# A change to a kernel

A Trainium2 kernel in raw Bass. Each change is traced through the code before it is run; then its result is given, and at the end why.

## The inputs

From the reference program:

~~~python
kernel_name = 'mk_gnn_resnorm_d4_gnn_r32_5e09a2'
~~~

The reference program's inputs, by name, type and shape:

~~~text
x: float32 [3125, 128]
src: int32 [50000]
dst: int32 [50000]
edge_attr_128: float32 [50000, 128]
L0_gnn_u: float32 [1, 64]
L0_gnn_W1a: float32 [256, 256]
L0_gnn_b1a: float32 [256]
L0_gnn_W1b: float32 [256, 256]
L0_gnn_b1b: float32 [256]
L0_gnn_W2a: float32 [384, 256]
L0_gnn_b2a: float32 [256]
L0_gnn_W2b: float32 [256, 128]
L0_gnn_b2b: float32 [128]
L1_gnn_W1: float32 [128, 128]
L1_gnn_att_src1: float32 [4, 32]
L1_gnn_att_dst1: float32 [4, 32]
L1_gnn_b1: float32 [128]
L1_gnn_W2: float32 [128, 128]
L1_gnn_att_src2: float32 [1, 128]
L1_gnn_att_dst2: float32 [1, 128]
L1_gnn_b2: float32 [128]
L2_gnn_Ws0: float32 [128, 256]
L2_gnn_Wn0: float32 [128, 256]
L2_gnn_b0: float32 [256]
L2_gnn_Ws1: float32 [256, 256]
L2_gnn_Wn1: float32 [256, 256]
L2_gnn_b1: float32 [256]
L2_gnn_Ws2: float32 [256, 128]
L2_gnn_Wn2: float32 [256, 128]
L2_gnn_b2: float32 [128]
L3_gnn_mlp_w: float32 [128, 128]
L3_gnn_mlp_b: float32 [128]
L3_gnn_scale: float32 [128]
~~~

## The kernel

This version passes the check below. Parts that the changes do not touch are left out, as marked.

~~~python
from contextlib import ExitStack
import concourse.bass as bass
from concourse import mybir
F32 = mybir.dt.float32
BF16 = mybir.dt.bfloat16
I32 = mybir.dt.int32
ALU = mybir.AluOpType
ACT = mybir.ActivationFunctionType
AX_X = mybir.AxisListType.X
P = 128
N_NODES, N_EDGES, D = 3125, 50000, 128
NB = -(-N_EDGES // P)
NT = 26
NODES = NT * P
S = NB + NT - 1
G = 4
PAIRS = 4
UNROLL = 4
NG = S // G
CH = 98
NCH = 4
BCH = S // 4
# ... lines 23 to 32 stand in the diff
           "mlpT": (1, 128), "b2a": (1, 2), "sb0": (1, 2), "sb1": (1, 2)}
BIAS_ROWS = {"sb2": 128, "mlp_b": 128}
SPREAD_ROWS = {"b1a": 256, "b2b": 128, "gb1": 128, "gb2": 128, "scale": 128}
def offsets(sizes):
    at, out = 0, {}
# ... lines 38 to 44 left out
PASSES = ["mlp", "gat1", "gat2", "sage0", "sage1", "sage2", "pool"]
ROW = {"mlp": 256, "gat1": D + HEADS, "gat2": D + 1, "sage0": 128, "sage1": 256, "sage2": 128, "pool": 128}
# ... lines 47 to 54 stand in the diff
RING = 4
TABLE_PARTS = 4
NPACK = -(-NT // 4)
TERMS = (384, 448)
def fills_read(upto, who):
# ... lines 60 to 66 stand in the diff
        def sem(name):
            return ctx.enter_context(nc.semaphore(name))
        table = {k: nc.dram_tensor(f"table_{k}", (NODES, ROW[k]), F32, kind="Internal").ap() for k in PASSES}
# ... lines 70 to 80 stand in the diff
        r_sb = sb("r_sb", [P, R_COLS])
        ident = sb("ident", [P, P])
        ones = sb("ones", [P, P])
        iota_i = sb("iota_i", [P, S], I32)
        iota = sb("iota", [P, S])
        part_i = sb("part_i", [P, 1], I32)
        part = sb("part", [P, 1])
        src_idx = sb("src_idx", [P, S + 2 * G], I32)
        dst_rel = sb("dst_rel", [P, S])
# ... lines 90 to 95 stand in the diff
        gcat = {"gat1": sb("gcat1", [P, D + 2 * HEADS]), "gat2": sb("gcat2", [P, D + 2])}
        att_block = sb("att_block", [P, 2 * HEADS])
        head_mask = sb("head_mask", [P, HEADS])
        small = sb("small", [P, 8, NT * HEADS])
        stat = sb("stat", [P, 3, NT])
        inv_row = sb("inv_row", [P, NT])
        leaks = sb("leaks", [P, 2, 3, G * HEADS])
        idx_stage = sb("idx_stage", [P, PAIRS, 2 * G], I32)
        rows = sb("rows", [P, 2, G, 256])
        onehot = sb("onehot", [P, 2, G, P])
        ea_sb = sb("ea_sb", [P, 2, G, P])
        s_run = sb("s_run", [P, 2, G * P])
        w_run = sb("w_run", [P, 2, G * P])
        flat = big[:, :, :].rearrange("p a n -> p (a n)")
        def part_of_big(at, n):
            return flat[:, at:at + n]
        lo = 3 * NODES
# ... lines 113 to 138 left out
        row_b = part_of_big(8640, 4 * 2 * P // 2).bitcast(BF16).rearrange("p (q k e) -> p q k e", q=4, k=2)
        sum_T = big[:, 0:3, :]
        def sum_rows(k):
# ... lines 142 to 147 stand in the diff
        hp = y_flat[:, 2048:3072].rearrange("p (b n) -> p b n", b=2)
        hidden = h_sb[:, :, :].rearrange("p t f -> p (t f)")[:, 0:8 * COLS].rearrange("p (k u n) -> p k u n", k=2, u=4)
        flags = y_sb[0:1, :, :].rearrange("p t f -> p (t f)")
# ... lines 151 to 154 left out
        def weight(name, c, m0=0, m=None):
            n = WEIGHTS[name][1]
            at = W_AT[name] + c * n + m0
            return w_sb[:, at:at + (n - m0 if m is None else m)]
# ... lines 159 to 182 left out
        fill_done, read_by = sem("fill_done"), {"act": sem("read_by_act"), "dve": sem("read_by_dve")}
        table_written = sem("table_written")
        acc_zeroed = sem("acc_zeroed")
# ... lines 186 to 196 left out
        sums_scaled = sem("sums_scaled")
        edges_weighed, loops_weighed, loops_added, attended = (
            sem("edges_weighed"), sem("loops_weighed"), sem("loops_added"), sem("attended"))
# ... lines 200 to 209 stand in the diff
        edge_product, pre_ready, parts_ready, elu_ready = (
            sem("edge_product"), sem("pre_ready"), sem("parts_ready"), sem("elu_ready"))
# ... lines 212 to 220 left out
        def has(g, back=0):
            return not isinstance(g, int) or 0 <= g - back < NG
        def early(x, n):
            return isinstance(x, int) and x < n
        def slots(eng, slot, tail, head=2, tiles_of=None, ways=2):
            head = -(-head // UNROLL) * UNROLL
            def tiles(g, groups):
                if not tiles_of or not has(g, tiles_of[1]):
                    return [()] * groups
                values = step_values(tiles_of[0], tile_i, g - tiles_of[1], NT - 1, groups)
                return [(values[u * G:(u + 1) * G],) for u in range(groups)]
            for g in range(head):
                slot(g, g % ways, *tiles(g, 1)[0])
            with eng.Fori(head // UNROLL, NG // UNROLL) as i:
                values = tiles(i * UNROLL, UNROLL)
                for u in range(UNROLL):
                    slot(i * UNROLL + u, u % ways, *values[u])
            for g in range(NG, NG + tail):
                slot(g, g % ways, *tiles(g, 1)[0])
        def half(g, b):
            return g // 2 if isinstance(g, int) else (g - b) // 2
        def step_values(eng_type, ints, g, top, groups=1):
            return nc.values_load_multi_w_load_instructions(
# ... lines 244 to 256 stand in the diff
            sp.dma_start(edges_in[0:CH, :], edges_i).then_inc(edges_loaded, 16)
            sp.dma_start(xT[:, :], xT_in).then_inc(x_loaded, 16)
            def write_parts(to, rows_sb, per, ready):
                units = packs(per)
                for i in range(TABLE_PARTS):
                    lo, hi = (-(-len(units) * k // TABLE_PARTS) for k in (i, i + 1))
                    tiles = slice(units[lo][0], units[hi - 1][-1] + 1)
                    sp.wait_ge(*ready(hi - 1))
                    sp.dma_start(to[:, tiles, :], rows_sb[:, tiles, :]).then_inc(table_written, 16)
# ... lines 266 to 292 left out
                def slot(s, b):
                    if has(s, 1):
                        if not early(s, 3):
                            sp.wait_ge(rise_ready, n * NG + s - 2)
                        load_rows_of(neg_rows, neg_b, neg_loaded, s - 1, 1 - b)
                    if has(s):
                        if not heads:
                            load_ea(s, b, taken, n * NG)
                        else:
                            if not early(s, 2):
                                sp.wait_ge(rel_ready, n * NG + s - 1)
                            load_rows_of(rel_rows, rel_b, rel_loaded, s, b)
# ... lines 305 to 316 left out
            for u, tiles in enumerate(packs(4)):
                sp.wait_ge(x_ready, 3 * NPACK + u + 1)
# ... lines 319 to 323 left out
        @block.gpsimd
        def _(pool):
            pool.iota(iota_i[:, :], pattern=[[1, S]], base=0, channel_multiplier=0).then_inc(iotas_ready, 1)
# ... lines 327 to 335 stand in the diff
                def pair(p, par, peeled):
                    for b in range(2):
                        if not (peeled and p * 2 < n):
# ... lines 339 to 345 stand in the diff
                        for j in range(G):
                            pool.indirect_dma_start(
                                to[(2 * par + b) % n][:, j, 0:ROW[k]], None, table[k],
# ... lines 349 to 368 stand in the diff
            pe.wait_ge(below_ready, 1)
            for c in range(NCH):
                mm = pe.matmul(ps[0:NT - 1, 0, 0:1], below[0:CH, c, 0:NT - 1], ones[0:CH, 0:1],
# ... lines 372 to 376 left out
            def fill(name, u):
                n = FIRST_FILL[name] + u
                if n >= RING:
                    who = FILLS[n - RING][2]
                    pe.wait_ge(read_by[who], fills_read(n - RING + 1, who))
                return ps[:, n % RING, :]
            def row_products(name, per, width, terms, bias, wait_for=None):
                for u, tiles in enumerate(packs(per)):
                    bank = fill(name, u)
                    if wait_for:
                        wait_for(tiles)
                    for i, t in enumerate(tiles):
                        to = bank[:, i * width:(i + 1) * width]
                        for n, (act, w) in enumerate(terms):
                            mm = pe.matmul(to, act[:, pick(t)], w, start=(n == 0),
                                           stop=(n == len(terms) - 1 and bias is None))
                        if bias is not None:
                            mm = pe.matmul(to, ones[0:1, :], bias, start=False, stop=True)
                    mm.then_inc(fill_done, 1)
            def column_products(name, terms_of):
                for c in range(NCOL):
                    at = slice(c * COLS, (c + 1) * COLS)
                    for m in range(2):
                        bank = fill(name, 2 * c + m)
                        terms = terms_of(m)
                        for n, (w, act) in enumerate(terms):
                            mm = pe.matmul(bank[:, 0:COLS], w, act[:, at], start=(n == 0), stop=(n == len(terms) - 1))
                        mm.then_inc(fill_done, 1)
            def turn_rows(name, of, ready, before=0):
                for u, tiles in enumerate(packs(4)):
                    bank = fill(name, u)
                    pe.wait_ge(ready, before + u + 1)
                    for i, t in enumerate(tiles):
                        mm = pe.transpose(bank[:, i * P:(i + 1) * P], of(t), ident[:, :])
                    mm.then_inc(fill_done, 1)
# ... lines 412 to 472 left out
            for m in range(2):
                for u, tiles in enumerate(packs(4)):
                    bank = fill("mT", 7 * m + u)
# ... lines 476 to 478 left out
            for u, tiles in enumerate(packs(4)):
                bank = fill("flag", u)
                for i, t in enumerate(tiles):
                    mm = pe.transpose(bank[0:1, i * P:(i + 1) * P], mean[:, t, 2 * P:2 * P + 1], ident[:, :])
                mm.then_inc(fill_done, 1)
            pe.wait_ge(read_by["act"], fills_read(FIRST_FILL["hid0"], "act"))
# ... lines 485 to 488 left out
            def wait_for_hidden(tiles):
                pe.wait_ge(hid0_ready, 2 * -(-(tiles[-1] + 1) * P // COLS))
            row_products("out0", 4, D, [(big[:, 0, :], weight("W2b", 0)), (big[:, 1, :], weight("W2b", 1))], None,
                         wait_for_hidden)
# ... lines 493 to 504 stand in the diff
                width = SUMS[k]
                if heads:
                    pe.wait_ge(adst_ready, n + 1)
                def take(x, b):
                    pe.wait_ge(gathered[b], 16 * G * (loads_before(k) + half(x, b) + 1))
                    if not heads:
                        pe.wait_ge(ea_loaded[b], 16 * G * (NG // 2 + half(x, b) + 1))
                    if not early(x, 2):
                        pe.wait_ge(hp_ready, at + x - 1)
                    for j in range(G):
                        if heads:
                            mm = pe.transpose(ps[:, 2 + b, j * P:(j + 1) * P], rows[:, b, j, 0:D], ident[:, :])
                        else:
                            to = ps[:, b, j * P:(j + 1) * P]
# ... lines 519 to 575 left out
                def finish(x, b):
                    pe.wait_ge(turned_ready, at + x + 1)
# ... lines 578 to 584 stand in the diff
                def slot(s, b, tiles=None):
                    turn_both(s, b)
                    if has(s, 1):
                        take(s - 1, 1 - b)
                    if has(s, 1) and heads:
                        spread_logits(s - 1, 1 - b)
                    if has(s) and heads:
                        add_terms(s, b, tiles)
                    if has(s, 4):
                        finish(s - 4, b)
                slots(pe, slot, 4, head=6, tiles_of=(mybir.EngineType.PE, 0) if heads else None)
            pe.wait_ge(read_by["act"], fills_read(FIRST_FILL["gT"], "act"))
            softmax_pass("gat1")
            turn_rows("gT", lambda t: y_sb[:, t, :], g1_ready)
            pe.wait_ge(read_by["act"], fills_read(FIRST_FILL["h2"], "act"))
            row_products("h2", 3, D + 2, [(big[:, 3, :], gcat["gat2"][:, :])], None)
# ... lines 601 to 645 stand in the diff
            softmax_pass("pool")
            for u, tiles in enumerate(packs(4)):
                bank = fill("last", 2 * u)
# ... lines 649 to 651 left out
                mm.then_inc(fill_done, 1)
                bank = fill("last", 2 * u + 1)
                pe.wait_ge(read_by["act"], fills_read(FIRST_FILL["last"] + 2 * u + 1, "act"))
                for i, t in enumerate(tiles):
                    to = bank[:, i * D:(i + 1) * D]
                    pe.matmul(to, xT[:, pick(t)], weight("mlpT", 0), start=True, stop=False)
                    mm = pe.matmul(to, ones[0:1, :], bias_row("mlp_b"), start=False, stop=True)
                mm.then_inc(fill_done, 1)
        @block.scalar
        def _(act):
            links = [0]
            def link(ins):
                links[0] += 1
                ins.then_inc(act_link, 1)
                act.wait_ge(act_link, links[0])
# ... lines 667 to 672 stand in the diff
                n = FIRST_FILL[name] + u
                act.wait_ge(fill_done, n + 1)
                return ps[:, n % RING, :]
            def copy_rows(name, per, width, to, func=ACT.Copy):
                for u, tiles in enumerate(packs(per)):
                    bank = filled(name, u)[:, 0:len(tiles) * width].rearrange("p (t f) -> p t f", f=width)
                    act.activation(to[:, tiles[0]:tiles[-1] + 1, 0:width], bank, func).then_inc(read_by["act"], 1)
            def copy_turned(name, to):
                for u, tiles in enumerate(packs(4)):
                    bank = filled(name, u)
                    act.activation(to[:, tiles[0] * P:(tiles[-1] + 1) * P], bank[:, 0:len(tiles) * P], ACT.Copy)\
                       .then_inc(read_by["act"], 1)
# ... lines 685 to 729 left out
            for c in range(NCOL):
                for m in range(2):
                    u = 2 * c + m
                    bank = filled("hid0", u)
# ... lines 734 to 737 left out
                    act.activation(pos_node(u % 4), bank[:, 0:COLS], ACT.Relu, bias=weight("b2a", 0)[:, m:m + 1])\
                       .then_inc(read_by["act"], 1)
                    low_exp(u)
            def norm(n):
                for u in range(NPACK):
                    act.wait_ge(centered, (n - 1) * NPACK + u + 1)
                    at = pack_columns(u)
                    act.activation(spare[:, at], y_flat[:, at], ACT.Square).then_inc(squared, 1)
                act.wait_ge(var_ready, n)
                act.activation(stat[:, 1, :], stat[:, 2, :], ACT.Sqrt).then_inc(rooted, 1)
# ... lines 748 to 754 stand in the diff
                extra = 2 * heads if heads else D
                def make_logits(x, b):
# ... lines 757 to 763 left out
                def copy_turned_sums(x, b):
                    act.wait_ge(turn_done, at + x + 1)
                    if not early(x, 2):
                        act.wait_ge(summed, base[k] + x - 1)
# ... lines 768 to 780 left out
                def slot(s, b):
                    if has(s, 3):
                        square_distances(k, s - 3, 1 - b, last_rel)
                    if has(s, 4):
                        copy_turned_sums(s - 4, b)
                    if has(s, 1) and heads:
                        make_logits(s - 1, 1 - b)
                    if has(s, 3):
                        mark_edges(n, s - 3, 1 - b)
                    if has(s, 2):
                        exponentials(s - 2, b)
# ... lines 792 to 797 left out
            for step in range(NPACK + 1):
                if step < NPACK:
                    at = pack_columns(step)
                    act.wait_ge(attended, step + 1)
                    act.activation(spare[:, at], y_flat[:, at], ACT.Relu, scale=-1.0).then_inc(negative_ready, 1)
# ... lines 803 to 811 left out
            def relu_columns(name, bias, to):
                for c in range(NCOL):
                    for m in range(2):
# ... lines 815 to 821 stand in the diff
            norm(3)
            softmax_pass("pool")
            for u, tiles in enumerate(packs(4)):
                at = pack_columns(u)
                act.activation(xT[:, at], filled("last", 2 * u)[:, 0:len(tiles) * P], ACT.Copy).then_inc(read_by["act"], 1)
                act.activation(y_flat[:, at], filled("last", 2 * u + 1)[:, 0:len(tiles) * D], ACT.Relu)\
                   .then_inc(read_by["act"], 1)
            norm(4)
        @block.vector
        def _(dve):
            links = [0]
            def link(ins):
# ... lines 834 to 839 stand in the diff
            link(dve.tensor_copy(part[:, :], part_i[:, :]))
            link(dve.tensor_scalar(ident[:, :], iota[:, 0:P], part[:, 0:1], None, ALU.is_equal))
# ... lines 842 to 900 left out
            dve.tensor_copy(bc[:, :], filled("Wc", 2)[0:1, 0:256]).then_inc(read_by["dve"], 1)
            dve.tensor_copy(gcat["gat1"][:, D:D + 2 * HEADS], filled("att", 0)[:, 0:2 * HEADS])\
               .then_inc(read_by["dve"], 1)
            dve.tensor_copy(gcat["gat2"][:, D:D + 2], filled("att", 1)[:, 0:2]).then_inc(read_by["dve"], 1)
            dve.tensor_copy(gcat["gat1"][:, 0:D], weight("gW1", 0))
            link(dve.tensor_copy(gcat["gat2"][:, 0:D], weight("gW2", 0)))
            def zero(k, what):
                dve.memset(what, 0.0).then_inc(acc_zeroed, 1)
                dve.wait_ge(acc_zeroed, PASSES.index(k) + 1)
            def make_onehot(k, g, b, values):
                dve.tensor_tensor(onehot[:, b], iota[:, 0:P].unsqueeze(1).to_broadcast([P, G, P]),
                                  values[:, bass.ds(g * G, G)].unsqueeze(2).to_broadcast([P, G, P]),
                                  ALU.is_equal).then_inc(onehot_ready, 1)
# ... lines 914 to 920 stand in the diff
                return add
            def accumulate(k, g, tiles, bank_of, acc):
                add = adding(k, g, tiles, bank_of, acc)
                for j in range(G):
                    add(j)
            dve.wait_ge(rows_stored, 128)
            mean = sum_rows("mlp")
            dve.wait_ge(table_written, 16 * TABLE_PARTS)
            link(dve.memset(pos_part[:, :, :, 256:257], 1.0))
            def mlp_slot(g, b, tiles=None):
                if isinstance(g, int) and g == 3:
                    dve.wait_ge(acc_zeroed, 1)
                if has(g, 3):
                    dve.wait_ge(summed, g - 2)
                    add = adding("mlp", g - 3, tiles, lambda j: ps[:, 4 + j, 0:SUMS["mlp"]].unsqueeze(1),
                                 lambda t: mean[:, bass.ds(t, 1), :])
# ... lines 937 to 962 left out
            link(dve.tensor_tensor(mean, mean, inv_row[:, :].unsqueeze(2).to_broadcast([P, NT, SUMS["mlp"]]),
                                   ALU.mult))
# ... lines 965 to 979 left out
            def per_node(a):
                return a.unsqueeze(2).to_broadcast([P, a.shape[1], D])
            def of_pack(u):
                return slice(packs(4)[u][0], packs(4)[u][-1] + 1)
            def bank_rows(name, u):
                return filled(name, u)[:, 0:len(packs(4)[u]) * D].rearrange("p (t f) -> p t f", f=D)
# ... lines 986 to 1017 left out
                dve.tensor_tensor(y_sb[:, of_pack(u), :], bank_rows("out0", u), x_sb[:, of_pack(u), :], ALU.add)\
# ... lines 1019 to 1034 left out
            def softmax_pass(k):
# ... lines 1036 to 1106 left out
                def slot(s, b, tiles=None):
# ... lines 1108 to 1133 left out
                    if has(s, 3):
                        run_weights(s - 3, 1 - b)
                    add(3)
# ... lines 1137 to 1143 stand in the diff
                m = NT * heads
                def sm(i):
                    return small[:, i, 0:m].rearrange("p (t h) -> p t h", t=NT)
                total, top = acc[:, :, D:D + heads], acc[:, :, D + heads:D + 2 * heads]
# ... lines 1148 to 1164 left out
                first = n * NPACK
                def over(a, u):
# ... lines 1167 to 1175 left out
                def add_loop(u):
                    dve.wait_ge(edges_weighed, first + u + 1)
                    dve.wait_ge(loops_weighed, first + u + 1)
                    dve.tensor_tensor(y_sb[:, of_pack(u), :], y_sb[:, of_pack(u), :], loop[:, of_pack(u), :], ALU.add)\
                       .then_inc(loops_added, 1)
                def add_bias(u):
                    dve.wait_ge(loops_added, first + u + 1)
                    row = spread(bias).unsqueeze(1).to_broadcast([P, len(packs(4)[u]), D])
# ... lines 1184 to 1190 stand in the diff
                dve.tensor_scalar(y_sb[:, of_pack(u), :], y_sb[:, of_pack(u), :], 0.0, None, ALU.max)\
                   .then_inc(positive_ready, 1)
            def join_elu(u):
                dve.wait_ge(positive_ready, u + 1)
                dve.scalar_tensor_tensor(y_sb[:, of_pack(u), :],
                                         spare.rearrange("p (t f) -> p t f", t=NT)[:, of_pack(u), :], -1.0,
                                         y_sb[:, of_pack(u), :], ALU.add, ALU.add).then_inc(g1_ready, 1)
            in_packs(*attention_output("gat1", softmax_pass("gat1"), "gb1"), pause, pause, positive_side, join_elu)
            dve.wait_ge(read_by["act"], fills_read(FIRST_FILL["x2T"], "act"))
            split_terms("gat2")
            def join_attention(u):
                dve.wait_ge(attended, NPACK + u + 1)
# ... lines 1203 to 1253 stand in the diff
            def bound_totals(u):
                dve.tensor_scalar(totals(u), totals(u), 1.0, None, ALU.max).then_inc(totals_bounded, 1)
# ... lines 1256 to 1262 left out
            def scale_output(u):
                dve.wait_ge(read_by["act"], fills_read(FIRST_FILL["last"] + 2 * u + 2, "act"))
                row = spread("scale").unsqueeze(1).to_broadcast([P, len(packs(4)[u]), D])
                dve.tensor_tensor(y_sb[:, of_pack(u), :], y_sb[:, of_pack(u), :], row, ALU.mult).then_inc(y_half, 1)
            def add_both_residuals(u):
                dve.wait_ge(y_half, u + 1)
                dve.scalar_tensor_tensor(y_sb[:, of_pack(u), :], x_sb[:, of_pack(u), :], 2.0, y_sb[:, of_pack(u), :],
                                         ALU.mult, ALU.add).then_inc(y_made, 1)
            dve.wait_ge(table_written, 16 * 7 * TABLE_PARTS)
            norm(4, bound_totals, invert_totals, divide, pause, scale_output, add_both_residuals)
def lay_out(inputs):
    import numpy as np
    a = {k: np.asarray(v) for k, v in inputs.items()}
# ... lines 1276 to 1281 stand in the diff
    dst[-1] = -1
    tables = [src, dst[1:-1], dst[:-2], dst[2:]]
    edges_i = np.ascontiguousarray(np.stack(tables).reshape(4, NCH, CH, P).transpose(2, 0, 1, 3)).reshape(CH, -1)
    ea = np.zeros((NB * P, D), np.float32)
    ea[:N_EDGES] = a["edge_attr_128"]
    ea_blocks = np.ascontiguousarray(ea.reshape(NB, P, D).transpose(0, 2, 1))
    x_rows = np.zeros((NODES, D), np.float32)
# ... lines 1289 to 1301 left out
 "Ws0": a["L2_gnn_Ws0"], "Wn0": a["L2_gnn_Wn0"],
# ... lines 1303 to 1306 left out
    for name, (c, m) in WEIGHTS.items():
        cols.append(weights[name].reshape(c, P, m).transpose(1, 0, 2).reshape(P, c * m))
    bias = {"sb2": a["L2_gnn_b2"],
# ... lines 1310 to 1316 stand in the diff
    }
def kernel(**inputs):
# ... lines 1319 to 1330 left out
~~~

## The check

Each version is built for the chip and then run in the instruction-level simulator with its race detector on. The run must end, and the outputs must be finite and agree with the reference within bounds. A version can fail by a data race, a semaphore race, a deadlock, NaN or inf, wrong values, a read of memory that it has not written, or a refusal by the build. The simulator fills memory that was never written with NaN and refuses most reads of bytes that still belong to an earlier tile.

## Change 1, to the kernel above

~~~diff
--- before.py
+++ after.py
@@ -23,10 +23,15 @@
 COLS = 416
 NCOL = NODES // COLS
 PAD_NODE = NODES - 1
+RING_BLOCKS = 52
+RING_GROUPS = RING_BLOCKS // G
+NBG = -(-NB // G)
+LAG = -(-(G - 1 + NT) // G)
 NEG = -1.0e30
 EPS = 1e-5
 HEADS = 4
 assert NG % (2 * PAIRS) == 0 and NG % UNROLL == 0 and UNROLL % 2 == 0 and S % (2 * G) == 0 and NCH * CH >= NB and NCOL * COLS == NODES and S <= 512 and NT * P > N_NODES + 1
+assert RING_BLOCKS % G == 0 and RING_GROUPS > LAG + 1 and NB <= 8 * RING_BLOCKS
 WEIGHTS = {"W1a": (2, 256), "W1bT": (2, 256), "W2a": (3, 256), "W2b": (2, 128), "gW1": (1, 128), "gW2": (1, 128),
            "gW1T": (1, 128), "gW2T": (1, 128), "att1": (1, 2), "att2": (1, 2), "b1b": (1, 2),
            "Ws0": (1, 256), "Wn0": (1, 256), "Ws1": (2, 256), "Wn1": (2, 256), "Ws2": (2, 128), "Wn2": (2, 128),
@@ -47,8 +52,8 @@
 SUMS = {"mlp": 2 * P + 1, "gat1": D + 2 * HEADS, "gat2": D + 2, "sage0": P, "sage1": 2 * P, "sage2": P, "pool": 2 * D}
 SOFTMAX = {"gat1": (0, HEADS), "gat2": (1, 1), "pool": (2, 0)}
 STAGES = [("tab0", 13, "dve"), ("Wc", 3, "dve"), ("att", 2, "dve"), ("mT", 14, "act"), ("flag", 7, "act"),
-          ("hid0", 16, "act"), ("out0", 7, "dve"), ("x1T", 7, "act"), ("h1", 9, "act"), ("invT", 7, "act"),
-          ("gT", 7, "act"), ("h2", 9, "act"), ("x2T", 7, "act"), ("sh0", 16, "act"), ("p1", 13, "act"),
+          ("hid0", 16, "act"), ("out0", 7, "dve"), ("x1T", 7, "act"), ("h1", 9, "act"),
+          ("gT", 7, "act"), ("h2", 9, "act"), ("x2T", 7, "act"), ("aT", 7, "act"), ("sh0", 16, "act"), ("p1", 13, "act"),
           ("sh1", 16, "act"), ("p2", 7, "act"), ("out2", 7, "dve"), ("last", 14, "act")]
 FILLS = [(name, u, who) for name, n, who in STAGES for u in range(n)]
 FIRST_FILL = {name: [f[0] for f in FILLS].index(name) for name, _, _ in STAGES}
@@ -60,7 +65,17 @@
     return sum(f[2] == who for f in FILLS[:upto])
 def packs(per):
     return [list(range(a, min(a + per, NT))) for a in range(0, NT, per)]
-def program(nc, edges_i, ea_blocks, x_rows, xT_in, wpack, bpack, rpack, out):
+SAGE = ["sage0", "sage1", "sage2"]
+SUMMED_ON_DVE = ["mlp", "gat1", "gat2", "sage1", "pool"]
+def ring_counts():
+    out, had = {}, [0] * RING_GROUPS
+    for k in SAGE:
+        for j in range(NBG):
+            had[j % RING_GROUPS] += 16 * min(G, NB - j * G)
+            out[k, j] = had[j % RING_GROUPS]
+    return out
+RING_COUNT = ring_counts()
+def program(nc, edges_i, src_blocks, ea_blocks, x_rows, xT_in, wpack, bpack, rpack, out):
     with ExitStack() as ctx:
         def sb(name, shape, dt=F32):
             return ctx.enter_context(nc.sbuf_tensor(name, shape, dt))
@@ -70,11 +85,10 @@
         neg_rows = nc.dram_tensor("neg_rows", (S, P), BF16, kind="Internal").ap()
         rel_rows = nc.dram_tensor("rel_rows", (S, P), BF16, kind="Internal").ap()
         ps = ctx.enter_context(nc.psum_tensor("ps", [P, 8, 512], F32))
-        big = sb("big", [P, 5, NODES])
+        big = sb("big", [P, 6, NODES])
         x_sb = sb("x_sb", [P, NT, D])
         xT = sb("xT", [P, NODES])
         h_sb = sb("h_sb", [P, NT, D + 2 * HEADS])
-        inv_T = sb("inv_T", [P, NODES])
         y_sb = sb("y_sb", [P, NT, D])
         w_sb = sb("w_sb", [P, W_COLS])
         b_sb = sb("b_sb", [1, B_COLS])
@@ -90,6 +104,9 @@
         last_rel = sb("last_rel", [P, S])
         tile_i = sb("tile_i", [1, S], I32)
         block_i = sb("block_i", [1, S], I32)
+        slot_i = sb("slot_i", [1, S], I32)
+        src_block = sb("src_block", [P, NB], I32)
+        zeros = sb("zeros", [1, 512])
         adst = sb("adst", [P, NT, 3 * HEADS], BF16)
         Wc = sb("Wc", [P, 2, 256])
         bc = sb("bc", [1, 256])
@@ -142,6 +159,9 @@
             at = lo if k == "sage2" else 0
             return part_of_big(at, NT * SUMS[k]).rearrange("p (t f) -> p t f", t=NT)
         spare = big[:, 2, :]
+        node_sums = ps[:, 0:7, :].rearrange("p a n -> p (a n)")[:, 0:NODES].rearrange("p (t f) -> p t f", t=NT)
+        slot_f = s_run[0:1, 0, 0:S]
+        over = s_run[0:1, 1, 0:S]
         big_rows = big[:, 3:5, :].rearrange("p a n -> p (a n)").rearrange("p (t f) -> p t f", t=NT)
         y_flat = y_sb[:, :, :].rearrange("p t f -> p (t f)")
         turned = y_flat[:, 0:2048].rearrange("p (b g f) -> p b g f", b=2, g=G)
@@ -200,10 +220,12 @@
         totals_bounded, totals_inverted = sem("totals_bounded"), sem("totals_inverted")
         negative_ready, positive_ready = sem("negative_ready"), sem("positive_ready")
         agg_scaled = sem("agg_scaled")
+        slots_ready, sums_read = sem("slots_ready"), sem("sums_read")
+        ring_filled = [sem(f"ring_filled{q}") for q in range(RING_GROUPS)]
+        src_loaded = sem("src_loaded")
         agg3_ready = sem("agg3_ready")
         out_written = sem("out_written")
         gathered = [sem("gathered0"), sem("gathered1")]
-        wide_gathered = [sem(f"wide_gathered{q}") for q in range(4)]
         idx_staged, pool_tick = sem("idx_staged"), sem("pool_tick")
         onehot_ready, summed, accumulated = sem("onehot_ready"), sem("summed"), sem("accumulated")
         ea_loaded = [sem("ea_loaded0"), sem("ea_loaded1")]
@@ -244,13 +266,13 @@
                 ints[0:1, bass.ds(g * G, groups * G)], engines=(eng_type,), min_val=0, max_val=top,
                 skip_runtime_bounds_check_because="the merge path, counted on the chip, stays in the grid")[1]
         base = {k: NG * n for n, k in enumerate(PASSES)}
-        def row_buffers(k):
-            if k == "sage1":
-                more = y_flat[:, 0:2 * G * 256].rearrange("p (b g f) -> p b g f", b=2, g=G)
-                return [rows[:, 0], rows[:, 1], more[:, 0], more[:, 1]], wide_gathered
-            return [rows[:, 0], rows[:, 1]], gathered
+        def ring_of(k):
+            at = {"sage0": 0, "sage1": 0, "sage2": 2 * NODES}[k]
+            return part_of_big(at, RING_BLOCKS * ROW[k]).rearrange("p (r f) -> p r f", f=ROW[k])
         def loads_before(k):
-            return sum(NG // 2 for p in PASSES[:PASSES.index(k)] if p != "sage1")
+            return sum(NG // 2 for p in PASSES[:PASSES.index(k)] if p not in SAGE)
+        def sums_before(k):
+            return G * NG * sum(p in SUMMED_ON_DVE for p in PASSES[:PASSES.index(k)])
         block = ctx.enter_context(nc.Block())
         @block.sync
         def _(sp):
@@ -327,9 +349,9 @@
             pool.iota(part_i[:, :], pattern=[[0, 1]], base=0, channel_multiplier=1).then_inc(iotas_ready, 1)
             pool.wait_ge(src_ready, 1)
             def gather_pass(k, *freed):
-                to, loaded = row_buffers(k)
+                to, loaded = [rows[:, 0], rows[:, 1]], gathered
                 n = len(to)
-                first = base[k] // 2
+                staged = loads_before(k) // (NG // 2) * (NG // 2 + 1)
                 def stage(pair, to):
                     pool.tensor_copy(idx_stage[:, to, :], src_idx[:, bass.ds(pair * 2 * G, 2 * G)])\
                         .then_inc(idx_staged, 1)
@@ -339,7 +361,7 @@
                             for read, read_at in freed:
                                 pool.wait_ge(read, read_at + p * 2 + b - (n - 1))
                         if b == 0:
-                            pool.wait_ge(idx_staged, PASSES.index(k) * (NG // 2 + 1) + p + 1)
+                            pool.wait_ge(idx_staged, staged + p + 1)
                             pool.sem_inc(pool_tick, 1)
                         else:
                             stage(p + 1, (par + 1) % PAIRS)
@@ -349,20 +371,32 @@
                                 bass.IndirectOffsetOnAxis(idx_stage[:, par, b * G + j:b * G + j + 1], 0))\
                                 .then_inc(loaded[(2 * par + b) % n], 16)
                 pool.wait_ge(table_written, 16 * TABLE_PARTS * (PASSES.index(k) + 1))
-                if first:
-                    pool.wait_ge(idx_staged, PASSES.index(k) * (NG // 2 + 1))
+                if staged:
+                    pool.wait_ge(idx_staged, staged)
                 stage(0, 0)
                 for p in range(PAIRS):
                     pair(p, p, True)
                 with pool.Fori(1, NG // (2 * PAIRS)) as i:
                     for p in range(PAIRS):
                         pair(i * PAIRS + p, p, False)
+            def gather_blocks(k):
+                ring = ring_of(k)
+                pool.wait_ge(table_written, 16 * TABLE_PARTS * (PASSES.index(k) + 1))
+                for j in range(NBG):
+                    if j >= RING_GROUPS:
+                        pool.wait_ge(summed, base[k] + j - RING_GROUPS + LAG)
+                    for block in range(j * G, min((j + 1) * G, NB)):
+                        pool.indirect_dma_start(
+                            ring[:, block % RING_BLOCKS, :], None, table[k],
+                            bass.IndirectOffsetOnAxis(src_block[:, block:block + 1], 0))\
+                            .then_inc(ring_filled[j % RING_GROUPS], 16)
+            pool.wait_ge(src_loaded, 16)
             gather_pass("mlp", (pre_ready, 0))
             gather_pass("gat1", (leak_ready, 0), (taken, 0))
             gather_pass("gat2", (leak_ready, NG), (taken, NG))
-            gather_pass("sage0", (summed, base["sage0"]))
-            gather_pass("sage1", (summed, base["sage1"]))
-            gather_pass("sage2", (summed, base["sage2"]))
+            gather_blocks("sage0")
+            gather_blocks("sage1")
+            gather_blocks("sage2")
             gather_pass("pool", (taken, 2 * NG))
         @block.tensor
         def _(pe):
@@ -493,12 +527,6 @@
             turn_rows("x1T", lambda t: x_sb[:, t, :], x_ready)
             pe.wait_ge(read_by["act"], fills_read(FIRST_FILL["h1"], "act"))
             row_products("h1", 3, D + 2 * HEADS, [(xT, gcat["gat1"][:, :])], None)
-            for u, tiles in enumerate(packs(4)):
-                bank = fill("invT", u)
-                for i, t in enumerate(tiles):
-                    mm = pe.matmul(bank[:, i * P:(i + 1) * P], inv_row[:, t:t + 1].to_broadcast([P, P]), ident[:, :],
-                                   start=True, stop=True)
-                mm.then_inc(fill_done, 1)
             def softmax_pass(k):
                 n, heads = SOFTMAX[k]
                 at, all_at = n * NG, base[k]
@@ -578,7 +606,7 @@
                     pe.wait_ge(onehot_ready, all_at + x + 1)
                     for j in range(G):
                         if not early(x, 1) and j % 2 == 0:
-                            pe.wait_ge(accumulated, G * (all_at + x - 1) + j + 2)
+                            pe.wait_ge(accumulated, sums_before(k) + G * (x - 1) + j + 2)
                         mm = pe.matmul(ps[:, 6 + j // 2, (j % 2) * 256:(j % 2) * 256 + width], onehot[:, b, j, :],
                                        turned[:, b, j, 0:width], start=True, stop=True)
                     mm.then_inc(summed, 1)
@@ -601,45 +629,66 @@
             pe.wait_ge(read_by["act"], fills_read(FIRST_FILL["x2T"], "act"))
             softmax_pass("gat2")
             turn_rows("x2T", lambda t: x_sb[:, t, :], x_ready, NPACK)
-            def sum_pass(k, by_row):
+            def clear_sums():
+                for bank in range(7):
+                    n = min(512, NODES - bank * 512)
+                    pe.matmul(ps[:, bank, 0:n], ones[0:1, :], zeros[0:1, 0:n], start=True, stop=False,
+                              skip_group_check=True)
+            def step_ints(ints, g, top):
+                return nc.values_load_multi_w_load_instructions(
+                    ints[0:1, g * G:(g + 1) * G], engines=(mybir.EngineType.PE,), min_val=0, max_val=top,
+                    skip_runtime_bounds_check_because="the merge path, counted on the chip, stays in the grid")[1]
+            def sum_pass(k):
                 all_at = base[k]
-                chunks = ROW[k] // P
-                buffers, loaded = row_buffers(k)
-                ways = len(buffers)
-                def slot(g, q):
-                    b = q % 2
-                    if ways == 2:
-                        pe.wait_ge(loaded[q], 16 * G * (loads_before(k) + half(g, q) + 1))
-                    else:
-                        pe.wait_ge(loaded[q], 16 * G * ((g - q) // 4 + 1))
+                ring = ring_of(k)
+                clear_sums()
+                for g in range(NG):
+                    b = g % 2
+                    tiles = step_ints(tile_i, g, NT - 1)
+                    slots_of = step_ints(slot_i, g, RING_BLOCKS - 1)
+                    blocks = min(g, NBG - 1)
+                    pe.wait_ge(ring_filled[blocks % RING_GROUPS], RING_COUNT[k, blocks])
                     pe.wait_ge(onehot_ready, all_at + g + 1)
-                    if not early(g, 2):
-                        pe.wait_ge(accumulated, G * (all_at + g - 1))
+                    def row(j, half):
+                        return ring[:, bass.ds(slots_of[j], 1), half * P:(half + 1) * P].rearrange("p o f -> p (o f)")
                     for j in range(G):
-                        to = ps[:, 4 + 2 * b + j // 2, (j % 2) * 256:(j % 2) * 256 + 256]
-                        if by_row:
-                            mm = pe.matmul(to[:, 0:P], onehot[:, b, j, :], buffers[q][:, j, 0:P], start=True, stop=True)
-                        else:
-                            for c in range(chunks):
-                                mm = pe.matmul(to[:, c * P:(c + 1) * P], buffers[q][:, j, c * P:(c + 1) * P],
-                                               onehot[:, b, j, :], start=True, stop=True)
+                        to = node_sums[:, bass.ds(tiles[j], 1), :].rearrange("p o f -> p (o f)")
+                        mm = pe.matmul(to, onehot[:, b, j, :], row(j, 0), start=False, stop=False, skip_group_check=True)
+                    if k == "sage1":
+                        if g:
+                            pe.wait_ge(accumulated, sums_before(k) + G * g)
+                        for j in range(G):
+                            mm = pe.matmul(ps[:, 7, j * P:(j + 1) * P], onehot[:, b, j, :], row(j, 1), start=True, stop=True)
                     mm.then_inc(summed, 1)
-                slots(pe, slot, 0, ways=ways)
-            sum_pass("sage0", False)
-            pe.wait_ge(agg_scaled, 1)
+            pe.wait_ge(slots_ready, 1)
+            pe.wait_ge(read_by["act"], fills_read(FIRST_FILL["aT"], "act"))
+            sum_pass("sage0")
+            pe.wait_ge(sums_read, NPACK)
+            turn_rows("aT", lambda t: y_sb[:, t, :], agg_scaled)
             pe.wait_ge(read_by["act"], fills_read(FIRST_FILL["sh0"], "act"))
             column_products("sh0", lambda m: [(weight("Ws0", 0, m * P, P), xT),
                                               (weight("Wn0", 0, m * P, P), sum_T[:, 0, :])])
             pe.wait_ge(read_by["act"], fills_read(FIRST_FILL["p1"], "act"))
-            row_products("p1", 2, 256, [(big[:, 3, :], weight("Wn1", 0)), (big[:, 4, :], weight("Wn1", 1))], None)
-            sum_pass("sage1", False)
-            pe.wait_ge(agg_scaled, 2)
-            column_products("sh1", lambda m: [(weight("Ws1", 0, m * P, P), big[:, 3, :]),
-                                              (weight("Ws1", 1, m * P, P), big[:, 4, :]),
-                                              (ident[:, :], sum_T[:, m, :])])
+            row_products("p1", 2, 256, [(big[:, 4, :], weight("Wn1", 0)), (big[:, 5, :], weight("Wn1", 1))], None)
+            pe.wait_ge(read_by["act"], fills_read(FIRST_FILL["sh1"], "act"))
+            sum_pass("sage1")
+            pe.wait_ge(agg_scaled, 2 * NPACK)
+            for c in range(NCOL):
+                at = slice(c * COLS, (c + 1) * COLS)
+                for m in range(2):
+                    bank = fill("sh1", 2 * c + m)
+                    pe.matmul(bank[:, 0:COLS], weight("Ws1", 0, m * P, P), big[:, 4, at], start=True, stop=False)
+                    for t in range(at.start // P, -(-at.stop // P)):
+                        lo, hi = max(at.start, t * P), min(at.stop, (t + 1) * P)
+                        pe.matmul(bank[:, lo - at.start:hi - at.start], (h_sb if m == 0 else y_sb)[:, t, 0:P],
+                                  ident[:, lo - t * P:hi - t * P], start=False, stop=False)
+                    pe.matmul(bank[:, 0:COLS], weight("Ws1", 1, m * P, P), big[:, 5, at], start=False, stop=True)\
+                      .then_inc(fill_done, 1)
             pe.wait_ge(read_by["act"], fills_read(FIRST_FILL["p2"], "act"))
             row_products("p2", 4, D, [(big[:, 0, :], weight("Wn2", 0)), (big[:, 1, :], weight("Wn2", 1))], None)
-            sum_pass("sage2", True)
+            pe.wait_ge(read_by["act"], fills_read(FIRST_FILL["out2"], "act"))
+            sum_pass("sage2")
+            pe.wait_ge(sums_read, 3 * NPACK)
             row_products("out2", 4, D, [(big[:, 0, :], weight("Ws2", 0)), (big[:, 1, :], weight("Ws2", 1))],
                          bias_row("sb2"))
             pe.wait_ge(read_by["dve"], fills_read(FIRST_FILL["last"], "dve"))
@@ -667,6 +716,7 @@
             act.dma_start(w_sb[:, :], wpack).then_inc(weights_loaded, 16)
             act.dma_start(b_sb[:, :], bpack).then_inc(weights_loaded, 16)
             act.dma_start(r_sb[:, :], rpack.rearrange("o n -> (o n)").partition_broadcast(P)).then_inc(weights_loaded, 16)
+            act.dma_start(src_block[:, :], src_blocks).then_inc(src_loaded, 16)
             act.dma_start(x_sb[:, :, :], x_rows.rearrange("(t p) f -> p t f", p=P)).then_inc(x_rows_loaded, 16)
             fills = [0]
             def filled(name, u):
@@ -748,7 +798,6 @@
             norm(1)
             copy_turned("x1T", xT)
             copy_rows("h1", 3, D + 2 * HEADS, h_sb)
-            copy_turned("invT", inv_T)
             def softmax_pass(k):
                 n, heads = SOFTMAX[k]
                 at = n * NG
@@ -815,7 +864,8 @@
                         bank = filled(name, 2 * c + m)
                         act.activation(big[:, to + m, c * COLS:(c + 1) * COLS], bank[:, 0:COLS], ACT.Relu,
                                        bias=weight(bias, 0)[:, m:m + 1]).then_inc(read_by["act"], 1)
-            relu_columns("sh0", "sb0", 3)
+            copy_turned("aT", big[:, 0, :])
+            relu_columns("sh0", "sb0", 4)
             copy_rows("p1", 2, 256, low)
             relu_columns("sh1", "sb1", 0)
             copy_rows("p2", 4, D, h_sb)
@@ -834,6 +884,7 @@
                 links[0] += 1
                 ins.then_inc(dve_link, 1)
                 dve.wait_ge(dve_link, links[0])
+            dve.memset(zeros[:, :], 0.0)
             link(dve.memset(ones[:, :], 1.0))
             dve.wait_ge(iotas_ready, 2)
             dve.tensor_copy(iota[:, :], iota_i[:, :])
@@ -914,7 +965,7 @@
             def adding(k, g, tiles, bank_of, acc):
                 def add(j):
                     to = acc(tiles[j])
-                    done = G * (base[k] + g) + j
+                    done = sums_before(k) + G * g + j
                     if not (isinstance(done, int) and done == 0):
                         dve.wait_ge(accumulated, done)
                     dve.tensor_tensor(to, to, bank_of(j), ALU.add).then_inc(accumulated, 1)
@@ -1137,7 +1188,7 @@
                     if has(s, 3):
                         run_products(s - 3, 1 - b)
                 slots(dve, slot, 5, head=6, tiles_of=(mybir.EngineType.DVE, 5))
-                dve.wait_ge(accumulated, G * (all_at + NG))
+                dve.wait_ge(accumulated, sums_before(k) + G * NG)
                 return acc
             def attention_output(k, acc, bias):
                 n, heads = SOFTMAX[k]
@@ -1184,7 +1235,7 @@
                     dve.tensor_tensor(y_sb[:, of_pack(u), :], y_sb[:, of_pack(u), :], row, ALU.add)\
                        .then_inc(attended, 1)
                 return weigh_edges, weigh_loop, add_loop, add_bias
-            dve.wait_ge(read_by["act"], fills_read(FIRST_FILL["invT"], "act"))
+            dve.wait_ge(read_by["act"], fills_read(FIRST_FILL["gT"], "act"))
             split_terms("gat1")
             def positive_side(u):
                 dve.wait_ge(g_low, u + 1)
@@ -1203,51 +1254,61 @@
                 dve.tensor_tensor(y_sb[:, of_pack(u), :], y_sb[:, of_pack(u), :], x_sb[:, of_pack(u), :], ALU.add)\
                    .then_inc(y_made, 1)
             norm(2, *attention_output("gat2", softmax_pass("gat2"), "gb2"), join_attention)
-            def sum_pass(k, by_row):
+            link(dve.tensor_copy(slot_f, block_i[:, :]))
+            for n in (4, 2, 1):
+                link(dve.tensor_scalar(over, slot_f, float(n * RING_BLOCKS), float(-n * RING_BLOCKS), ALU.is_ge, ALU.mult))
+                link(dve.tensor_tensor(slot_f, slot_f, over, ALU.add))
+            dve.tensor_copy(slot_i[:, :], slot_f).then_inc(slots_ready, 1)
+            def sum_pass(k):
                 all_at = base[k]
-                chunks = ROW[k] // P
-                rows_acc = sum_rows(k) if by_row else None
-                zero(k, rows_acc if by_row else big[:, 0:chunks, :])
-                def slot(g, b, tiles=None):
-                    if has(g):
-                        if not early(g, 2):
-                            dve.wait_ge(summed, all_at + g - 1)
-                        make_onehot(k, g, b, dst_rel)
-                    if has(g, 1):
-                        q = 1 - b
-                        dve.wait_ge(summed, all_at + g)
-                        if by_row:
-                            accumulate(k, g - 1, tiles, lambda j: ps[:, 4 + 2 * q + j // 2, (j % 2) * 256:(j % 2) * 256 + P]
-                                       .unsqueeze(1), lambda t: rows_acc[:, bass.ds(t, 1), :])
-                        else:
-                            accumulate(k, g - 1, tiles, lambda j: ps[:, 4 + 2 * q + j // 2,
-                                                              (j % 2) * 256:(j % 2) * 256 + chunks * P]
-                                       .rearrange("p (c n) -> p c n", c=chunks),
-                                       lambda t: big[:, 0:chunks, bass.ds(t * P, P)])
-                slots(dve, slot, 1, tiles_of=(mybir.EngineType.DVE, 1))
-                dve.wait_ge(accumulated, G * (all_at + NG))
-            sum_pass("sage0", False)
-            dve.tensor_tensor(big[:, 0, :], big[:, 0, :], inv_T[:, :], ALU.mult).then_inc(agg_scaled, 1)
-            dve.wait_ge(table_written, 16 * 5 * TABLE_PARTS)
-            sum_pass("sage1", False)
-            dve.tensor_tensor(big[:, 0, :], big[:, 0, :], inv_T[:, :], ALU.mult)
-            link(dve.tensor_tensor(big[:, 1, :], big[:, 1, :], inv_T[:, :], ALU.mult))
-            dve.sem_inc(agg_scaled, 1)
+                for g in range(NG):
+                    if g >= 2:
+                        dve.wait_ge(summed, all_at + g - 1)
+                    make_onehot(k, g, g % 2, dst_rel)
+                    if k == "sage1" and g:
+                        add_wide(g - 1)
+                if k == "sage1":
+                    add_wide(NG - 1)
+                    dve.wait_ge(accumulated, sums_before(k) + G * NG)
+                dve.wait_ge(summed, all_at + NG)
+            def add_wide(g):
+                tiles = step_values(mybir.EngineType.DVE, tile_i, g, NT - 1)
+                dve.wait_ge(summed, base["sage1"] + g + 1)
+                accumulate("sage1", g, tiles, lambda j: ps[:, 7, j * P:(j + 1) * P].unsqueeze(1),
+                           lambda t: y_sb[:, bass.ds(t, 1), :])
+            def scaled_sums(u, to):
+                return dve.tensor_tensor(to[:, of_pack(u), 0:D], node_sums[:, of_pack(u), :],
+                                         per_node(inv_row[:, of_pack(u)]), ALU.mult)
+            dve.sem_inc(acc_zeroed, 1)
+            sum_pass("sage0")
+            for u in range(NPACK):
+                scaled_sums(u, y_sb).then_inc(agg_scaled, 1)
+            dve.wait_ge(agg_scaled, NPACK)
+            dve.sem_inc(sums_read, NPACK)
+            dve.wait_ge(read_by["act"], fills_read(FIRST_FILL["sh0"], "act"))
+            zero("sage1", y_sb[:, :, :])
+            sum_pass("sage1")
+            for u in range(NPACK):
+                link(scaled_sums(u, h_sb))
+                dve.tensor_tensor(y_sb[:, of_pack(u), :], y_sb[:, of_pack(u), :], per_node(inv_row[:, of_pack(u)]),
+                                  ALU.mult).then_inc(agg_scaled, 1)
+            dve.wait_ge(agg_scaled, 2 * NPACK)
+            dve.sem_inc(sums_read, NPACK)
+            dve.sem_inc(acc_zeroed, 1)
             dve.wait_ge(read_by["act"], fills_read(FIRST_FILL["out2"], "act"))
-            sum_pass("sage2", True)
-            by_node = sum_rows("sage2")
-            def scale_sums(u):
-                dve.tensor_tensor(by_node[:, of_pack(u), :], by_node[:, of_pack(u), :],
-                                  per_node(inv_row[:, of_pack(u)]), ALU.mult).then_inc(sums_scaled, 1)
+            sum_pass("sage2")
+            for u in range(NPACK):
+                scaled_sums(u, y_sb).then_inc(sums_scaled, 1)
+            dve.wait_ge(sums_scaled, NPACK)
+            dve.sem_inc(sums_read, NPACK)
             def join_sage(u):
-                dve.wait_ge(sums_scaled, u + 1)
-                dve.tensor_tensor(y_sb[:, of_pack(u), :], bank_rows("out2", u), by_node[:, of_pack(u), :], ALU.add)\
+                dve.tensor_tensor(y_sb[:, of_pack(u), :], bank_rows("out2", u), y_sb[:, of_pack(u), :], ALU.add)\
                    .then_inc(read_by["dve"], 1)
             def add_residual(u):
                 dve.wait_ge(read_by["dve"], fills_read(FIRST_FILL["out2"] + u + 1, "dve"))
                 dve.scalar_tensor_tensor(y_sb[:, of_pack(u), :], y_sb[:, of_pack(u), :], 0.0, x_sb[:, of_pack(u), :],
                                          ALU.max, ALU.add).then_inc(y_made, 1)
-            norm(3, scale_sums, join_sage, add_residual)
+            norm(3, join_sage, add_residual)
             acc = softmax_pass("pool")
             def totals(u):
                 return acc[:, of_pack(u), D:2 * D]
@@ -1276,6 +1337,7 @@
     n = NCH * CH * P
     src = np.zeros(n, np.int32)
     src[:N_EDGES] = a["src"]
+    src_blocks = np.ascontiguousarray(src[:NB * P].reshape(NB, P).T)
     dst = np.full(n + 2, PAD_NODE, np.int32)
     dst[0] = -1
     dst[1:1 + N_EDGES] = a["dst"]
@@ -1310,7 +1372,7 @@
             "mlp_b": a["L3_gnn_mlp_b"]}
     spread = {"b1a": a["L0_gnn_b1a"], "b2b": a["L0_gnn_b2b"], "gb1": head_last(a["L1_gnn_b1"], 0), "gb2": a["L1_gnn_b2"], "scale": a["L3_gnn_scale"]}
     return {
-        "edges_i": edges_i, "ea_blocks": ea_blocks, "x_rows": x_rows, "xT_in": np.ascontiguousarray(x_rows.T),
+        "edges_i": edges_i, "src_blocks": src_blocks, "ea_blocks": ea_blocks, "x_rows": x_rows, "xT_in": np.ascontiguousarray(x_rows.T),
         "wpack": np.ascontiguousarray(np.concatenate(cols, axis=1)),
         "bpack": np.concatenate([bias[k].reshape(-1) for k in BIAS_ROWS]).reshape(1, -1),
         "rpack": np.concatenate([spread[k].reshape(-1) for k in SPREAD_ROWS]).reshape(1, -1),
~~~

### Trace

**Step 1. Hunks in order.**
- Constants: `RING_BLOCKS` 52, `RING_GROUPS` 13, `NBG` 98, `LAG` 8, two asserts.
- `STAGES`: drops `invT`, adds `aT` (7, act) before `sh0`.
- `ring_counts` and the `src_blocks` argument.
- SBUF: `big` 5 to 6 planes, `inv_T` gone, new `slot_i`, `src_block`, `zeros`. New views are `node_sums` (PSUM banks 0-6) and `slot_f`/`over` (in `s_run`).
- Semaphores: `slots_ready`, `sums_read`, 13 `ring_filled`, `src_loaded`; four `wide_gathered` removed.
- Helpers: `ring_of`, `loads_before`, `sums_before`.
- Pool: `gather_pass` staging count, new `gather_blocks`.
- PE: `invT` removed, static `sum_pass` accumulating in PSUM, `aT` turns, a new `sh1` loop.
- ACT: loads `src_block`, copies `aT`, sends `sh0` to planes 4-5.
- DVE: slot arithmetic, new sums, new `norm(3)` stages.
- Host: `src_blocks`.

**Step 2. Space.** In bytes per partition: `big` 79872; `x_sb`, `xT`, `y_sb` 39936; `h_sb` 14144; `w_sb` 4748*4 = 18992; `b_sb`+`r_sb` 4096; `ident`+`ones` 1024; `iota_i`, `iota`, `dst_rel`, `last_rel` 6656; `src_idx` 1696; `tile_i`, `block_i`, `slot_i` 4992; `src_block` 1564; `zeros` 2048; `adst` 624; `Wc`+`bc` 3072; `gcat` 1064. `small`, `stat`, `inv_row`, `leaks`, `idx_stage` add 4256; `rows` 8192; the four 4096-byte buffers 16384; scraps about 56. The total is about 208670 against roughly 212992 usable. It fits, provided the left-out lines hold only views. The semaphore total cannot be formed.

**Step 3. Is a ring slot overwritten while still needed?** Block b is read at steps up to b+25. Group j' ends at block 4j'+3, so its last step is 4j'+28, in PE group j'+7. The refill j = j'+13 waits `summed >= base[k] + j - RING_GROUPS + LAG` = base+j'+8, exactly the end of group j'+7. For j=13 this is base+8; for j=97, base+92. Matmuls complete in program order by the Trainium skill's TensorE page, so the increment on the last one covers the group.

**Step 4. Is a block read before it lands?** At step s the block is at most s, so group g needs block groups up to g. PE waits for each group in turn, clamped at 97. The last group has 391-388 = 3 blocks, hence 48, and `16 * min(G, NB - j * G)` agrees. Counts carry over passes. Could a later lap fill the count early? The refill j+13 is issued only after PE group j+7, past the wait on j, so each wait has one meaning. Pool at j needs PE through j-6, and PE needs ring groups only up to its own: no cycle.

**Step 5. Slot index.** For 390: minus 208 gives 182, minus 104 gives 78, minus 52 gives 26; 390 mod 52 = 26. Each dependent operation is in `link`. The final copy raises `slots_ready`, awaited by PE before its loads. `s_run` is free, since `norm(2)` follows all of gat2.

**Step 6. Overlaps in `big`.** The sage0 ring is 6656 elements, planes 0-1. Pool waits for the fourth table, written after `norm(2)`. `aT` goes to plane 0 after PE finished the ring, and `sh0` reads `sum_T[:, 0, :]`, the same plane. `sh0` outputs are planes 4-5, read by `p1` and `sh1`. The sage1 ring is 13312 elements, planes 0-3, and starts after table 5, hence after `p1`, after PE's reads of plane 0, and after the DMA read `low`. `sh1` outputs planes 0-1; the sage2 ring is planes 2-3. `out2` reads 0-1 untouched. `spare`, plane 2, is next used in `norm(3)`, after sage2. The definition of `low` is left out; being 6656 elements that formerly coexisted with planes 3-4, it also misses 4-5.

**Step 7. PSUM sums.** Tile t sits at columns 128t, four to a bank, never crossing one. `clear_sums` writes 512 columns in banks 0-5 and 256 in bank 6 with `start=True`, setting every bit with zeros, so later `start=False` writes add. No other `start=True` touches banks 0-6 until `sums_read` (7, then 21) or `agg_scaled` 14. In sage1 each pack's first half is linked before the `agg_scaled` increment, so 14 implies all reads ended. Clearing waits for the `x2T`, `p1` and `p2` evacuations through `read_by["act"]`.

**Step 8. Bank 7 in sage1.** PE group g waits `accumulated >= sums_before + 4g`, all adds of groups below g. DVE `add_wide(g-1)` waits `summed >= base+g`. At g=0 there is no wait, but gat2's readers have ended. At g=50, DVE makes one-hot 50 after `summed` base+49, then adds 49; PE runs banks 0-6 meanwhile. At g=103 the trailing `add_wide(NG - 1)` finishes. Neither a collision nor a cycle follows. The one-hot buffer g%2 is rewritten only after group g-2.

**Step 9. Counts elsewhere.** `accumulated` reaches 416 after mlp, 1248 after gat2, 1664 after sage1; the pool pass uses 416*4. `gathered` in pool starts from 156 pairs; staging is 3*53 = 159, matching three earlier passes. `acc_zeroed` reads 3 after gat2, 4 by `sem_inc`, 5 by memset, 6 by `sem_inc`, 7 for pool. Left-out lines with their own accumulated base are not visible.

**Step 10. `y_sb` and `h_sb`.** Sage0 means go to `y_sb`; PE turns them after `agg_scaled`. DVE zeroes `y_sb` only after ACT has copied every `aT` fill. `h_sb` takes the first half; PE reads it in `sh1` before `p2` is filled, so ACT's overwrite is ordered. Sage2 writes `y_sb` after `FIRST_FILL["out2"]`. `join_sage` reads it after `sums_scaled` 7.

**Step 11. `sh1` arithmetic.** For c=0, columns 0-416, t runs 0..3 with the last width 32; `h_sb[:, t].T @ ident` slices give feature by node. c=7 ends at 3328 with t=25. The first matmul opens all 416 columns and the pieces add.

**Step 12. Legality.** `scaled_sums` has one PSUM input; Pool touches only SBUF and DRAM. `ring[..., half * P:...]` merges a size-one dimension with a stride of 256, and 104 groups of register loads are unrolled. Whether the builder objects to either is not printed; the Trainium skill does not say. The `zeros` memset has no increment of its own, but VectorE is strict FIFO and later linked operations precede PE's use by far.

**Step 13. Removed parts.** With `invT` go its ACT copy and DVE wait; the replacement wait on `gT` still covers `h1`. Inside the PE function `lo` becomes local; no printed PE line uses the outer one.

**Step 14. Weighing.** No fault was reached. The riskiest new access is the ring refill under PE reads, closed by `summed >= base[k] + j - RING_GROUPS + LAG`. The remaining doubt lies in builder limits and unseen lines. A pass is forecast.

Verdict before the run: it passes the check (chance of passing: 75 in 100).

### Result

The version passed the check. It also gave the right result on a Trainium2 chip.

## Why change 1 passed

A near version failed with a data race:

~~~text
PsumBankConflict: PSUM bank conflict (core 0): DVE READ(ps) and the earlier PE WRITE(ps) both use PSUM bank 7, partitions 0-31, and nothing orders them: the earlier instruction is PE instruction #7617 and engine DVE is only synchronized with PE instructions through #7615.
Prior Instruction I-16455 :  PE Matmult out=[dt.float32@ps_set+3584:[[4096, 128], [1, 128]]] in=[dt.float32@big_set:R[PE_tmp_16453][[19968, 128], [1, 128]], dt.float32@onehot_set+512:[[1024, 128], [1, 128]]] start_tensor_calc=True stop_tensor_calc=True tile_size=(128, 128) tile_position=(0, 0) 
[cut]
~~~

From that version to this one:

~~~diff
--- before.py
+++ after.py
@@ -650,14 +650,14 @@
                     pe.wait_ge(ring_filled[blocks % RING_GROUPS], RING_COUNT[k, blocks])
                     pe.wait_ge(onehot_ready, all_at + g + 1)
+                    def row(j, half):
+                        return ring[:, bass.ds(slots_of[j], 1), half * P:(half + 1) * P].rearrange("p o f -> p (o f)")
                     for j in range(G):
-                        row = ring[:, bass.ds(slots_of[j], 1), :].rearrange("p o f -> p (o f)")
                         to = node_sums[:, bass.ds(tiles[j], 1), :].rearrange("p o f -> p (o f)")
-                        mm = pe.matmul(to, onehot[:, b, j, :], row[:, 0:P], start=False, stop=False,
-                                       skip_group_check=True)
-                        if k == "sage1":
-                            if g:
-                                pe.wait_ge(accumulated, sums_before(k) + G * (g - 1) + j + 1)
-                            mm = pe.matmul(ps[:, 7, j * P:(j + 1) * P], onehot[:, b, j, :], row[:, P:2 * P],
-                                           start=True, stop=True)
+                        mm = pe.matmul(to, onehot[:, b, j, :], row(j, 0), start=False, stop=False, skip_group_check=True)
+                    if k == "sage1":
+                        if g:
+                            pe.wait_ge(accumulated, sums_before(k) + G * g)
+                        for j in range(G):
+                            mm = pe.matmul(ps[:, 7, j * P:(j + 1) * P], onehot[:, b, j, :], row(j, 1), start=True, stop=True)
                     mm.then_inc(summed, 1)
             pe.wait_ge(slots_ready, 1)
~~~

The tightest place is PSUM bank 7 in `sage1`. Both sides of every group share it: PE writes four 128-column products there, and DVE adds them into `y_sb`. Add j of group g-1 raises `accumulated` to `sums_before(k) + G * (g - 1) + j + 1`.

The near version waited for just that value before rewriting column block j. After add 0 of group g-1, PE could write block 0 while DVE was still reading blocks 1 to 3 in the same bank. The columns differ, but the bank does not.

The message fits. PE instruction #7617, I-16455, writes `ps_set+3584`, and 3584 = 7 * 512, so it is block 0. Its operand `onehot_set+512` is buffer 1, so the group is odd. The DVE read is ordered only through PE #7615. It is likely one of the previous group's later blocks, since the message does not give its address.

Here `pe.wait_ge(accumulated, sums_before(k) + G * g)` stands before all four writes, so all four adds of group g-1 have ended. In the other direction, `dve.wait_ge(summed, base["sage1"] + g + 1)` holds the reads until the group's last matmul completes.

The deciding rule is on the Trainium skill's PSUM page and in the message: two engines must not use one bank and quadrant at once, even at disjoint columns. The version passed in the simulator and, as a separate result, on the chip.

The trace in hindsight. The forecast was right. Step 8 decided it: it put the PE wait at all adds of the groups below g and the DVE wait at the group's own `summed`, and the first of these is the order that the near version lacked. One count was false: step 1 lists two asserts among the constants, but the diff adds one `assert` line with three conditions. Nothing rested on it. The space sum (208668 bytes by recount, against the trace's "about 208670"), the ring lag, the slot for 390 and the counts 416, 1248, 1664 and 159 all recount. Step 6 on `low`, and step 2 on lines holding only views, rested on left-out lines. Step 12 left open whether the builder takes the sliced ring view and the unrolled register loads; the result settles both, and that the space and semaphores suffice.

To carry over. When a PSUM bank is handed back and forth between PE and DVE in column blocks, check that the writer waits for every read in the bank, not only for the read of the block it rewrites.
